# A change to a kernel

A Trainium2 kernel in Tile. Each change is traced through the code before it is run; then its result is given, and at the end why.

## The inputs

From the reference program:

~~~python
kernel_name = 'mk_adj_preln_d2_adj_128_7406d0'
~~~

The reference program's inputs, by name, type and shape:

~~~text
x: float32 [16, 1024, 128]
adj: float32 [16, 1024, 1024]
nodemask: int32 [16, 1024]
L0_gnn_Wq: float32 [128, 128]
L0_gnn_bq: float32 [128]
L0_gnn_Wk: float32 [128, 128]
L0_gnn_bk: float32 [128]
L0_gnn_Wv: float32 [128, 128]
L0_gnn_bv: float32 [128]
L0_gnn_Wo: float32 [128, 128]
L0_gnn_bo: float32 [128]
L1_gnn_Wr1: float32 [128, 128]
L1_gnn_Wx1: float32 [128, 128]
L1_gnn_b1: float32 [128]
L1_gnn_g1: float32 [128]
L1_gnn_be1: float32 [128]
L1_gnn_Wr2: float32 [128, 128]
L1_gnn_Wx2: float32 [128, 128]
L1_gnn_b2: float32 [128]
L1_gnn_g2: float32 [128]
L1_gnn_be2: float32 [128]
L1_gnn_Wr3: float32 [128, 128]
L1_gnn_Wx3: float32 [128, 128]
L1_gnn_b3: float32 [128]
L1_gnn_g3: float32 [128]
L1_gnn_be3: float32 [128]
L1_gnn_Wl: float32 [384, 128]
L1_gnn_bl: float32 [128]
~~~

## The kernel

This version passes the check below. Parts that the changes do not touch are left out, as marked.

~~~python
import math
from contextlib import ExitStack
from functools import partial
import concourse.bass as bass
import concourse.tile as tile
from concourse import mybir
from concourse.masks import make_identity, make_upper_triangular
from concourse._compat import with_exitstack
F32 = mybir.dt.float32
BF = mybir.dt.bfloat16
F16 = mybir.dt.float16
U8 = mybir.dt.uint8
I32 = mybir.dt.int32
AF = mybir.ActivationFunctionType
ALU = mybir.AluOpType
AX = mybir.AxisListType
PSUM = bass.MemoryType.PSUM
DRAM = bass.MemoryType.DRAM
P = 128
LN_EPS = 1e-5
BN_EPS = 1e-5
NORM_EPS = 1e-12
BIG = 1e30
ROUNDS = 7
def tri(k):
    return k * (k + 1) // 2
@with_exitstack
def swept(ctx: ExitStack, tc: tile.TileContext, t: dict, out: bass.AP, flag: bass.AP):
    nc = tc.nc
    x, adj, nodemask = t["x"], t["adj"], t["nodemask"]
    B, N, D = x.shape
    H = 8
    HD = D // H
    NB = N // P
    HB = NB // 2
    HN = N // 2
    const = ctx.enter_context(tc.tile_pool(name="const", bufs=1))
    dram = ctx.enter_context(tc.tile_pool(name="dram", bufs=1, space=DRAM))
    x1_d = [dram.tile([P, NB, D], F32, name=f"x1_d{b}") for b in range(B)]
    h0_d = [dram.tile([P, NB, D], F32, name=f"h0_d{b}") for b in range(B)]
    acc_d = [[dram.tile([P, NB, D], F32, name=f"acc_d{i}_{b}") for b in range(B)] for i in range(2)]
    aT_d = [[dram.tile([P, NB, HN], F32, name=f"aT_d{b}_{c}") for c in range(2)] for b in range(B)]
    ident = const.tile([P, P], F32, name="ident")
    make_identity(nc, ident)
    ident_bf = const.tile([P, P], BF, name="ident_bf")
    nc.vector.tensor_copy(ident_bf, ident)
    ones = const.tile([P, P], F32, name="ones")
    nc.vector.memset(ones, 1.0)
    ln_eps = const.tile([P, 1], F32, name="ln_eps")
    nc.vector.memset(ln_eps, LN_EPS)
    def bcast_vec(where, name):
        v = where.tile([P, D], F32, name=f"bc_{name}")
        nc.sync.dma_start(v, t[name].partition_broadcast(P))
        return v
    def mid(ap, n):
        return ap.unsqueeze(1).to_broadcast([P, n, ap.shape[-1]])
    def last(ap, d):
        return ap.unsqueeze(2).to_broadcast([P, ap.shape[-1], d])
    ones_bf = const.tile([P, P], BF, name="ones_bf")
    nc.vector.memset(ones_bf, 1.0)
    names = ["L0_gnn_bv", "L0_gnn_bo"] + [f"L1_gnn_b{i + 1}" for i in range(3)]
    bias3 = const.tile([P, len(names), D], BF, name="bias3")
    nc.vector.memset(bias3, 0.0)
    def biases():
        n = len(names)
        vecs = [shared.tile([1, n, D], F32, name=f"vecs{i}", tag="mr", bufs=4) for i in range(2)]
        for i, name in enumerate(names):
            nc.gpsimd.dma_start(vecs[0][:, i, :], t[name].rearrange("(o d) -> o d", o=1))
        pieces = [
            shared.tile([1, n, D], BF, name=f"pieces{i}", tag="xin" if i else "mr", bufs=3 if i else 4)
# ... lines 71 to 78 left out
        yield
    def start_with(ps_tile, i, rows=3):
        n = ps_tile.shape[1]
        nc.tensor.matmul(
            ps_tile.rearrange("p k d -> p (k d)"), ones_bf[:rows], bias3[:rows, i, :].unsqueeze(1).to_broadcast([rows, n, D]),
            start=True, stop=False,
        )
    mr_d = [dram.tile([P, NB, N], BF, name=f"mr_d{b}") for b in range(B)]
    kill = const.tile([P, B, NB], F32, name="kill")
    mf = const.tile([P, B * NB], F32, name="mf")
    shared = ctx.enter_context(tc.tile_pool(name="shared", bufs=1))
    def edges(L, b, c, queue, where):
        turn = ((L * B + b) * 2 + c) % 4
        aT = where.tile([P, NB, HN], F32, name=f"aT_{L}_{b}_{c}", tag=f"aT{turn}", bufs=1)
        queue.dma_start(aT, aT_d[b][c])
        mrs = []
        for h in range(2):
            mr = shared.tile([P, HB, HN], BF, name=f"mr_{L}_{b}_{c}_{h}", tag="mr", bufs=4)
            queue.dma_start(mr, mr_d[b][:, h * HB : (h + 1) * HB, c * HN : (c + 1) * HN])
            mrs.append(mr)
        return aT, mrs
    def masks(aT, mrs):
        def piece(h, j):
            part = aT[:, h * HB + j : h * HB + j + 2, :].rearrange("p j n -> p (j n)")
            nc.vector.scalar_tensor_tensor(
                part, mrs[h][:, j : j + 2, :].rearrange("p j n -> p (j n)"), 0.0, part, ALU.is_equal, ALU.mult
            )
        return [partial(piece, h, j) for h in range(2) for j in range(0, HB, 2)]
    mf2 = const.tile([P, B * NB], F32, name="mf2")
    bn_eps = const.tile([P, 1], F32, name="bn_eps")
    nc.vector.memset(bn_eps, BN_EPS)
    minus_half = const.tile([P, NB], F32, name="minus_half")
    nc.vector.memset(minus_half, -0.5)
    ps_s = ctx.enter_context(tc.tile_pool(name="ps_s", bufs=2, space=PSUM))
    ps_o = ctx.enter_context(tc.tile_pool(name="ps_o", bufs=1, space=PSUM))
    ps_m = ctx.enter_context(tc.tile_pool(name="ps_m", bufs=1, space=PSUM))
    ps_d = ctx.enter_context(tc.tile_pool(name="ps_d", bufs=1, space=PSUM))
    ahead = {}
    def first_part(p1):
        pool = p1.enter_context(tc.tile_pool(name="p1", bufs=2))
        one = p1.enter_context(tc.tile_pool(name="p1one", bufs=1))
        small = p1.enter_context(tc.tile_pool(name="p1small", bufs=4))
        xts = {}
        def load_x(b):
            if b < B and b not in xts:
                xts[b] = shared.tile([P, NB, D], F32, name=f"xt_{b}", tag="xin", bufs=3)
                nc.sync.dma_start(xts[b], x[b].rearrange("(k p) d -> p k d", p=P))
        turns = [(b, c, m) for b in range(B) for c in range(2) for m in range(NB)]
        tiles = {}
        def load(i, queue=nc.sync):
            if i >= len(turns):
                return
            b, c, m = turns[i]
            a = pool.tile([P, HB, P], F32, name=f"a_{b}_{c}_{m}", tag="a", bufs=3)
            queue.dma_start(
                a, adj[b, c * HN : (c + 1) * HN, m * P : (m + 1) * P].rearrange("(k p) m -> p k m", p=P)
            )
            tiles[i] = a
# ... lines 137 to 142 left out
        raw = pool.tile([P, 4, D], F32, name="raw", tag="kT")
        for i, name in enumerate(names):
            nc.sync.dma_start(raw[:, i, :], t[f"L0_gnn_{name}"])
        attn_w = one.tile([P, 4, D], F32, name="attn_w")
        wts = {name: attn_w[:, i, :] for i, name in enumerate(names)}
        bk = one.tile([P, 1], F32, name="bk")
        nc.sync.dma_start(bk, t["L0_gnn_bk"].rearrange("(d o) -> d o", o=1))
        own = one.tile([P, 2], F32, name="own")
# ... lines 151 to 156 left out
        bq = one.tile([P, 3], F32, name="bq")
        nc.sync.dma_start(bq[:, 2:3], t["L0_gnn_bq"].rearrange("(d o) -> d o", o=1))
        nr_i = shared.tile([B * NB, P], I32, name="nr_i", tag="ad", bufs=2)
        nc.sync.dma_start(nr_i, nodemask.rearrange("b (k p) -> (b k) p", p=P))
        def turn_weights():
            wps = ps_d.tile([P, 4, D], F32, name="wps", tag="d")
            for i in range(4):
                nc.tensor.transpose(wps[:, i, :], raw[:, i, :], ident)
            yield
            nc.vector.tensor_copy(attn_w, wps)
            nc.vector.tensor_tensor(bq[:, 0:2], own, bq[:, 2:3].to_broadcast([P, 2]), ALU.mult)
            yield
        def node_masks():
            nr_f = shared.tile([B * NB, P], F32, name="nr_f", tag="ad", bufs=2)
            nc.vector.tensor_copy(nr_f, nr_i)
            mps = ps_d.tile([P, 512], F32, name="mps", tag="d")
            nc.tensor.transpose(mps[:, : B * NB], nr_f, ident[: B * NB, : B * NB])
            nc.vector.tensor_copy(mf, mps[:, : B * NB])
            nc.vector.tensor_tensor(mf2, mf, mf, ALU.mult)
            nc.vector.tensor_scalar(
                kill.rearrange("p b k -> p (b k)"), mf, 0.0, -1e5, ALU.is_equal, ALU.mult
            )
        v1_both = shared.tile([P, 2, NB, H, 32], F32, name="v1_both", tag="aT2")
# ... lines 180 to 183 left out
        never = one.tile([P, P], BF, name="never")
        nc.vector.tensor_scalar(never, ident, -BIG, None, ALU.mult)
        signs = one.tile([P, NB, 2, B], F32, name="signs")
        zeros = one.tile([P, B * 2 * NB], F32, name="zeros")
        nothing = one.tile([P, 1], F32, name="nothing")
        nc.vector.memset(nothing, 0.0)
        eps8 = one.tile([P, 32], F32, name="eps8")
        nc.vector.memset(eps8, 0.0)
        nc.vector.memset(eps8[:, HD : HD + 1], 1e-8)
        rden = one.tile([P, B * 2, HB, H], BF, name="rden")
        def layer_norm_relu(dst, src, name, lo=0, hi=NB):
            st = shared.tile([P, NB, 6], F32, name=f"st_{name}_{lo}", tag="lnst", bufs=2)
            mv = shared.tile([P, NB, 2], F32, name=f"mv_{name}_{lo}", tag="lnmv", bufs=2)
# ... lines 197 to 203 left out
            rs = shared.tile([P, 2, NB], F32, name=f"rs_{name}_{lo}", tag="lnrs", bufs=2)
# ... lines 205 to 215 left out
        def prepare(b):
            yield False
            xt = xts.pop(b)
            h = shared.tile([P, NB, D], F32, name=f"h_{b}", tag="s", bufs=2)
            hT = shared.tile([P, N], F32, name=f"hT_{b}", tag="s", bufs=2)
            def turned(c, bank=(ps_m, "m")):
                pt = bank[0].tile([P, 512], F32, name=f"pt_{b}_{c}", tag=bank[1])
                for i in range(HB):
                    nc.tensor.transpose(pt[:, i * P : (i + 1) * P], h[:, c * HB + i, :], ident)
                yield "evict"
                nc.scalar.copy(hT[:, c * HN : (c + 1) * HN], pt[:, :HN])
            kT = pool.tile([P, N], F32, name=f"kT_{b}", tag="kT")
            def query(c, bank=(ps_m, "m")):
                pq = bank[0].tile([P, 512], F32, name=f"pq_{b}_{c}", tag=bank[1])
                nc.tensor.matmul(pq, wts["Wq"], hT[:, c * HN : (c + 1) * HN], start=True, stop=True)
                yield "evict"
                for g in range(2):
                    nc.scalar.activation(
                        qTs[c][:, g, :], pq, AF.Identity, bias=bq[:, g : g + 1], scale=own[:, g : g + 1]
                    )
            def key(c, bank=(ps_m, "m")):
                cc = slice(c * HN, (c + 1) * HN)
                pk = bank[0].tile([P, 512], F32, name=f"pk_{b}_{c}", tag=bank[1])
                nc.tensor.matmul(pk, wts["Wk"], hT[:, cc], start=True, stop=True)
                yield "evict"
                nc.scalar.activation(kT[:, cc], pk, AF.Identity, bias=bk)
            v1 = v1s[b % 2]
            def value(c, bank=(ps_m, "m")):
                pv = bank[0].tile([P, HB, D], F32, name=f"pv_{b}_{c}", tag=bank[1])
                start_with(pv, 0)
                for i in range(HB):
                    n = (c * HB + i) * P
                    nc.tensor.matmul(
                        pv[:, i, :], hT[:, n : n + P], wts["Wv"], start=False, stop=(i == HB - 1)
                    )
                yield "evict"
                nc.scalar.copy(
                    v1[:, c * HB : (c + 1) * HB, :, :HD], pv.rearrange("p k (h d) -> p k h d", d=HD)
                )
            if b == 0:
# ... lines 256 to 268 left out
                qTs = [pool.tile([P, 2, HN], F32, name=f"qT_{b}_0", tag="qT")]
# ... lines 270 to 276 left out
            else:
# ... lines 278 to 285 left out
                qTs = [pool.tile([P, 2, HN], F32, name=f"qT_{b}_0", tag="qT")]
# ... lines 287 to 293 left out
            qTs.append(pool.tile([P, 2, HN], F32, name=f"qT_{b}_1", tag="qT"))
            yield True
            yield from query(1)
        def conclude(b, c, acc, xt):
            yield False
            cx = small.tile([P, HB, H, HD], F32, name=f"cx_{b}_{c}", tag="cx", bufs=1)
            oTs = []
            for g in range(2):
                oT = small.tile([P, HN], F32, name=f"oT_{b}_{c}_{g}", tag="oT", bufs=2)
                nc.scalar.copy(oT, acc[g])
                oTs.append(oT)
            for g in range(2):
                yield True
                on = ps_m.tile([P, HB, 4, 32], F32, name=f"on_{b}_{c}_{g}", tag="m")
# ... lines 308 to 312 left out
                rd = small.tile([P, HB, 4], F32, name=f"rd_{b}_{c}_{g}", tag="rd", bufs=2)
# ... lines 314 to 319 left out
            pc = ps_m.tile([P, 512], F32, name=f"pc_{b}_{c}", tag="m")
# ... lines 321 to 325 left out
            cxT = small.tile([P, HN], F32, name=f"cxT_{b}_{c}", tag="oT", bufs=2)
            nc.scalar.copy(cxT, pc)
            yield True
            pr = ps_m.tile([P, HB, D], F32, name=f"pr_{b}_{c}", tag="m")
# ... lines 330 to 337 left out
            if c == 1:
                yield False
                nc.sync.dma_start(x1_d[b], xt)
                yield from layer_norm_relu(xt, xt, f"b{b}")
                nc.sync.dma_start(h0_d[b], xt)
        def begin_sage():
            yield False
            load_weights(0)
            load_weights(1)
            yield False
            fetch_h0(0)
            fetch_h0(1)
            for i in range(2):
                ys.append(shared.tile([P, NB, D + 1], F32, name=f"y_{i}", tag="xin", bufs=3))
                nc.gpsimd.memset(ys[i][:, :, D:], 1.0)
            hT = shared.tile([P, N], F32, name="h_0_0", tag="ad", bufs=2)
# ... lines 354 to 361 left out
        def fetch_first(b, queue):
            first_rows[b] = shared.tile([P, N], F32, name=f"ad_0_{b}", tag="mr", bufs=4)
            queue.dma_start(first_rows[b], adj[b, :P, :])
        beside = []
        def take_on(steps, at):
            beside.insert(at, [steps, next(steps)])
        def go_on_with(*kinds):
            for steps in beside[::-1] if kinds == ("first",) else beside:
                if steps[1] in kinds:
                    steps[1] = next(steps[0], None)
                    if steps[1] is None:
                        beside.remove(steps)
                    return
        def attention():
            late = None
            def values(acc, v1, m, g, es, ws):
                for j in range(4):
                    nc.tensor.matmul(
                        acc[g][32 * j : 32 * j + 32, :], v1[:, m, 2 * j + g, :],
                        ws[j // 2][:, j % 2, :], start=(m == 0), stop=False,
                    )
                for j in range(4):
                    nc.tensor.matmul(
                        acc[g][32 * j : 32 * j + 32, :], eps8,
                        es[j // 2][:, j % 2, :], start=False, stop=(m == NB - 1),
                    )
            def turn_over(i):
# ... lines 389 to 392 left out
                pa = ps_m.tile([P, 512], F32, name=f"pa_{b}_{c}_{m}", tag="m")
# ... lines 394 to 396 left out
                aT = pool.tile([P, 1, HN], F32, name=f"aT_{b}_{c}_{m}", tag="aT", bufs=3)
                nc.scalar.copy(aT[:, 0, :], pa)
                nc.sync.dma_start(aT_d[b][c][:, m, :], aT[:, 0, :])
                nomask = pool.tile([P, 4, HN], BF, name=f"nomask_{b}_{c}_{m}", tag="nomask", bufs=3)
                nc.scalar.activation(
                    nomask[:, 0, :], aT[:, 0, :], AF.Relu, bias=1.0, scale=-1e38, accum_out=zeros[:, i : i + 1]
                )
                for r in range(1, 4):
                    nc.sync.dma_start(nomask[: P - 32 * r, r, :], nomask[32 * r :, 0, :])
                    nc.sync.dma_start(nomask[P - 32 * r :, r, :], nomask[: 32 * r, 0, :])
                tiles[i] = (aT, nomask)
            first_turns = [turn_over(i) for i in range(2)]
            weights = turn_weights()
# ... lines 410 to 425 left out
            def scores(i, g):
                if made.get("of") == (i, g):
                    return made["scores"]
                b, c, m = turns[i]
                _, qTs, kT, _ = ready[b]
                nomask = tiles[i][1]
                mm = slice(m * P, (m + 1) * P)
                scs = [
                    ps_s.tile([P, 2, HN], F32, name=f"sc_{b}_{c}_{m}_{g}_{q}", tag="sc")
                    for q in range(2)
                ]
                for j in range(4):
                    for r in range(4):
                        rows, to = slice(32 * r, 32 * r + 32), 32 * ((r + j) % 4)
                        nc.tensor.matmul(
                            scs[j // 2][to : to + 32, j % 2, :], never[rows, rows], nomask[rows, j, :],
                            start=True, stop=False, tile_position=(32 * r, to),
                        )
                for j in range(4):
                    rows = slice(32 * j, 32 * j + 32)
                    nc.tensor.matmul(
                        scs[j // 2][:, j % 2, :], kT[rows, mm], qTs[c][rows, g, :],
                        start=False, stop=True, tile_position=(32 * j, 0),
                    )
                made["of"], made["scores"] = (i, g), scs
                return scs
            for i, (b, c, m) in enumerate(turns):
                if m == 0:
                    if c == 0:
                        xt, _, _, v1 = ready[b]
                    acc = [ps_o.tile([P, HN], F32, name=f"acc_{b}_{c}_{g}", tag=f"acc{g}") for g in range(2)]
# ... lines 457 to 464 left out
                for g in range(2):
                    scs = scores(i, g)
                    go_on_with(f"half {c}")
                    if g == 0:
# ... lines 469 to 480 left out
                    for q in range(2):
                        e = pool.tile([P, 2, HN], F32, name=f"e_{b}_{c}_{m}_{g}_{q}", tag="e", bufs=4)
                        nc.scalar.activation(e, scs[q], AF.Exp, scale=1.0 / math.sqrt(HD))
                        es.append(e)
                    go_on_with("evict by VectorE")
                    for q in range(2):
                        w = pool.tile([P, 2, HN], F32, name=f"w_{b}_{c}_{m}_{g}_{q}", tag="w", bufs=4)
# ... lines 488 to 490 left out
                    if m == 0 and g == 0 and i > 0:
                        take_on(conclude(*done), 1 if c == 0 else 0)
                        go_on_with(False)
                    go_on_with("evict")
                    if g == 0:
                        next(turning, None)
                    go_on_with(False)
                    if i + g + 1 < len(turns):
                        made["next"] = partial(scores, i + g, 1 - g)
# ... lines 500 to 505 left out
        upto = one.tile([P, P], BF, name="upto")
        make_upper_triangular(nc, upto, 1.0, diag=True)
        beyond = one.tile([P, P], BF, name="beyond")
        make_upper_triangular(nc, beyond, 1.0, diag=False)
        one_bf = one.tile([P, 1], BF, name="one_bf")
        nc.vector.memset(one_bf, 1.0)
        changed = one.tile([P, NB * B], F32, name="changed")
        MAGIC = 1.5 * 2.0**23
        def each(ap):
            return ap.unsqueeze(1).to_broadcast([P, B, P])
        def each_half(ap):
            return ap.unsqueeze(1).to_broadcast([P, B // 2, P])
        def twice(ap):
            return ap.unsqueeze(2).to_broadcast([P, B, 2])
        def over_rows(pairs):
            return pairs.unsqueeze(2).to_broadcast([P, B, P // 2, 2])
        def in_pairs(tile_):
            return tile_.rearrange("p b (i t) -> p b i t", t=2)
        def dilation():
            rks = [shared.tile([P, B // 2, N + 2], BF, name=f"rk{i}", tag=f"aT{i}") for i in range(2)]
            for rk in rks:
                nc.gpsimd.memset(rk[:, :, 0:2], 0)
            def rk(b, lo, hi):
                return rks[b // (B // 2)][:, b % (B // 2), lo:hi]
            blocks = {}
            def open_block(k):
                left = small.tile([P, B], F32, name=f"left_{k}", tag="left", bufs=2)
                right = signs[:, k, 1, :]
                if k == 0:
                    nc.vector.memset(left, 0.0)
                if k == NB - 1:
                    nc.vector.memset(right, 0.0)
                blocks[k] = (left, right, {}, {})
            def fetch(k, b):
                if k == 0:
                    if b not in first_rows:
                        fetch_first(b, nc.gpsimd)
                    blocks[0][2][b] = first_rows.pop(b)
                    return
                ad = shared.tile([P, N], F32, name=f"ad_{k}_{b}", tag="ad", bufs=2)
                nc.sync.dma_start(ad, adj[b, k * P : (k + 1) * P, :])
                blocks[k][2][b] = ad
# ... lines 548 to 567 left out
            def fetch_removed(k, b):
                if k > 0:
                    gl = shared.tile([P, N], BF, name=f"gl_{k}_{b}", tag="gl", bufs=2)
                    nc.sync.dma_start(gl[:, : k * P], mr_d[b][:, k, : k * P])
                    blocks[k][3][b] = gl
            def survive(k, b):
                if k > 0:
                    part = rk(b, 2, 2 + k * P)
                    nc.vector.scalar_tensor_tensor(
                        part, part, 0.0, blocks[k][3].pop(b)[:, : k * P], ALU.add, ALU.is_gt,
                        accum_out=blocks[k][0][:, b : b + 1],
                    )
            def last_two(k):
                for b in (B - 2, B - 1):
                    survive(k, b)
                    yield
# ... lines 584 to 592 left out
            for k in range(NB):
# ... lines 594 to 598 left out
                up = shared.tile([P, B, P], BF, name=f"up_{k}", tag="mr", bufs=4)
                go_on = shared.tile([P, B, P], BF, name=f"go_on_{k}", tag="mr", bufs=4)
# ... lines 601 to 606 left out
                w = shared.tile([P, B, P], F16, name=f"w_{k}", tag="mr", bufs=4)
# ... lines 608 to 619 left out
                valid = shared.tile([P, B, P], BF, name=f"valid_{k}", tag="mr", bufs=4)
                cs = small.tile([P, 6, B], F32, name=f"cs_{k}", tag="cs", bufs=2)
                total, most, half, onw, last1, prev = (cs[:, i, :] for i in range(6))
                for c, hb in enumerate(halves):
                    pd = ps_d.tile([P, B // 2, P], BF, name=f"pd_{k}_{c}", tag="d")
# ... lines 625 to 630 left out
                    else:
# ... lines 632 to 637 left out
                        end16 = small.tile([P, B, 2], F16, name=f"end16_{k}", tag="at16", bufs=2)
# ... lines 639 to 649 left out
                final = shared.tile([P, B, P], BF, name=f"final_{k}", tag="mr", bufs=4)
                nc.vector.tensor_tensor(in_pairs(final), in_pairs(w), over_rows(end16), ALU.is_equal)
                yield 1.3, 1
                hit = shared.tile([P, B, P], BF, name=f"hit_{k}", tag="mr", bufs=4)
                gone = vb = None
                parts = small.tile([P, 2, B], F32, name=f"parts_{k}", tag="parts", bufs=2)
# ... lines 656 to 659 left out
                for r in range(ROUNDS):
                    v = small.tile([P, 5, B], F32, name=f"v_{k}_{r}", tag="v", bufs=2)
# ... lines 662 to 676 left out
                    at16 = small.tile([P, B, 2], F16, name=f"at16_{k}_{r}", tag="at16", bufs=2)
                    nc.vector.scalar_tensor_tensor(at16, twice(high), -4096.0, twice(c), ALU.mult, ALU.add)
                    if r in full:
                        vb = small.tile([P, 2, B, 2], BF, name=f"vb_{k}_{r}", tag="vb", bufs=2)
# ... lines 681 to 688 left out
                    gone = ps_d.tile([P, 512], F32, name=f"gone_{k}_{r}", tag="d")
# ... lines 690 to 696 left out
                th = small.tile([P, 4, B], F32, name=f"th_{k}", tag="th", bufs=2)
# ... lines 698 to 717 left out
                for c, hb in enumerate(halves):
                    pd = ps_d.tile([P, B // 2, P], BF, name=f"pr_{k}_{c}", tag="d")
# ... lines 720 to 728 left out
                def known(b):
                    if k > 0 and b < B:
                        gms[b] = shared.tile([P, N], BF, name=f"gm_{k}_{b}", tag="gm", bufs=2)
                        nc.sync.dma_start(gms[b][:, :n0], mr_d[b][:, k, :n0])
                known(0)
                for i in range(B + 2):
                    b = i
                    if b < B:
                        wrs[b] = pool.tile([P, N], F16, name=f"wr_{k}_{b}", tag="wr", bufs=2)
# ... lines 738 to 741 left out
                    if 0 <= b:
                        pe = ps_d.tile([P, NB, P], BF, name=f"pe_{k}_{b}", tag="d")
                        for j in range(NB):
                            nc.tensor.transpose(pe[:, j, :], ers[b][:, j * P : (j + 1) * P], ident_bf)
                        ets[b] = pool.tile([P, NB, P], BF, name=f"et_{k}_{b}", tag="et", bufs=2)
# ... lines 747 to 752 left out
                    if 0 <= b < B:
                        er = ers[b] = pool.tile([P, N], BF, name=f"er_{k}_{b}", tag="er", bufs=3)
# ... lines 755 to 805 left out
        def judge():
            still = small.tile([P, 3], F32, name="still", bufs=1)
            nc.vector.tensor_reduce(still[:, 0:1], changed, AX.X, ALU.add)
            rd = rden.rearrange("p a i h -> p (a i h)")
            fits = pool.tile([P, B * NB * H], F32, name="fits", tag="kT")
# ... lines 811 to 820 left out
            pf = ps_m.tile([P, 512], F32, name="pf", tag="m")
            nc.tensor.matmul(pf[:, :2], ones, still[:, 0:2], start=True, stop=True)
            bad = small.tile([1, 2], F32, name="bad", bufs=1)
# ... lines 824 to 827 left out
    def bank(name, tag):
        if tag == "g":
            return ps_s.tile([P, 2, 512], F32, name=name, tag="sc")[:, 0, :]
        where, tag = banks[tag]
        return where.tile([P, 512], F32, name=name, tag=tag)
    places = [("Wr1", "Wx1", "Wr2", "Wx2"), ("Wr3", "Wx3", "Wl0", "Wl1"), ("Wl2", "bl")]
    wts = {}
    def load_weights(i):
        w4 = shared.tile([P, 4, D], F32, name=f"weights_{i}", tag="gl" if i < 2 else "gm", bufs=2)
        for j, name in enumerate(places[i]):
            wts[name] = w4[:, j, :]
            if name == "bl":
                nc.gpsimd.dma_start(wts[name], t["L1_gnn_bl"].partition_broadcast(P))
            elif name[:2] == "Wl":
                l = int(name[2])
                nc.gpsimd.dma_start(wts[name], t["L1_gnn_Wl"][l * P : (l + 1) * P, :])
            else:
                nc.gpsimd.dma_start(wts[name], t[f"L1_gnn_{name}"])
    ys = []
    def sums_so_far(L, b):
        prev = shared.tile([P, NB, D], F32, name=f"acc_{L}_{b}", tag="s", bufs=2)
        nc.gpsimd.dma_start(prev, x1_d[b] if L == 0 else acc_d[0][b])
        return prev
    def add_bias(b, prev):
        if b == 0:
            late["tb"] = shared.tile([P, NB, D], F32, name="tb", tag="xin", bufs=3)
        tb = late["tb"]
        for k0 in (0, HB):
            for k in range(k0, k0 + HB):
                nc.scalar.mul(tb[:, k, :], wts["bl"], mf[:, b * NB + k : b * NB + k + 1])
            yield
        nc.vector.tensor_tensor(prev, prev, tb, ALU.add)
        yield
    def output_part(L, b, c, hT, prev, tag):
        py = bank(f"py_{L}_{b}_{c}", tag).rearrange("p (k d) -> p k d", d=D)
# ... lines 863 to 875 left out
    def whole(steps):
        for _ in steps:
            pass
    h0s = {}
    def fetch_h0(b):
        if b < B:
            h0s[b] = shared.tile([P, NB, D], F32, name=f"h0in_{b}", tag="s", bufs=2)
            nc.gpsimd.dma_start(h0s[b], h0_d[b])
    def incoming_first(L, b, c, hT, tag="n"):
        pt = bank(f"ht_{b}_{c}", tag)
        for i in range(HB):
            nc.tensor.transpose(pt[:, i * P : (i + 1) * P], h0s[b][:, c * HB + i, :], ident)
        yield "evict"
        nc.scalar.copy(hT[:, c * HN : (c + 1) * HN], pt)
    def incoming(L, b, c, hT, affine):
        if L == 0:
            whole(incoming_first(L, b, c, hT))
        else:
            cc = slice(c * HN, (c + 1) * HN)
            nc.scalar.activation(hT[:, cc], hTs[b][:, cc], AF.Identity, bias=affine[:, 1:2], scale=affine[:, 0:1])
    def given(L, b, c, hT, tag="n"):
        pn = bank(f"pn_{L}_{b}_{c}", tag).rearrange("p (k d) -> p k d", d=D)
        for i in range(HB):
            n = (c * HB + i) * P
            nc.tensor.matmul(pn[:, i, :], hT[:, n : n + P], wts[f"Wr{L + 1}"], start=True, stop=True)
        yield "evict"
        nc.scalar.copy(ys[b % 2][:, c * HB : (c + 1) * HB, :D], pn)
    def nodes(L, b, c, hT, aT):
# ... lines 904 to 912 left out
        def evict():
            mine = late["pool"].tile([P, HB, D], F32, name=f"mine_{L}_{b}_{c}", tag="mine")
            nc.scalar.copy(mine, own)
            return mine
        mine = evict() if late else None
        pg = ps_s.tile([P, 2, 512], F32, name=f"pg_{L}_{b}_{c}", tag="sc")
# ... lines 919 to 936 left out
        o = pool.tile([P, HB, D], F32, name=f"o_{L}_{b}_{c}", tag="o")
# ... lines 938 to 943 left out
        sq = pool.tile([P, HB, D], F32, name=f"sq_{L}_{b}_{c}", tag="sq")
        nc.scalar.activation(sq, o, AF.Square)
        yield "scaled"
        f = small.tile([P, HB], F32, name=f"f_{L}_{b}_{c}", tag="f")
# ... lines 948 to 967 left out
    def fetch(i):
        if i < len(turns) and i not in ahead:
            ahead[i] = edges(*turns[i], nc.sync, shared if i % 4 < 3 else late["pool"])
    def go(steps, *names):
        for name in names:
            assert next(steps) == name
    late = {}
    hTs = []
    def move_in():
        late["pool"] = ctx.enter_context(tc.tile_pool(name="p2", bufs=2))
        fetch(3)
        for b in range(B):
            hTs.append(late["pool"].tile([P, N], F32, name=f"hT{b}", bufs=1))
        late["small"] = ctx.enter_context(tc.tile_pool(name="p2small", bufs=3))
        load_weights(2)
        norms = late["norms"] = late["small"].tile([P, 3, 2], F32, name="norms", bufs=1)
        for i in range(3):
            nc.gpsimd.dma_start(norms[:, i, 0:1], t[f"L1_gnn_g{i + 1}"].rearrange("(d o) -> d o", o=1))
            nc.gpsimd.dma_start(norms[:, i, 1:2], t[f"L1_gnn_be{i + 1}"].rearrange("(d o) -> d o", o=1))
        late["rdeg"] = late["small"].tile([P, B * NB], F32, name="rdeg", bufs=1)
    def new_stats(L):
        late["stats"] = late["small"].tile([P, 2 * B, 6], F32, name=f"stats{L}", tag="stats", bufs=2)
# ... lines 990 to 993 left out
    ):
# ... lines 995 to 997 left out
        nothing = lambda: None
        for L in range(3):
            if L > 0:
                new_stats(L)
                hT = shared.tile([P, N], F32, name=f"h_{L}_0", tag="ad", bufs=2)
# ... lines 1003 to 1008 left out
            for b in range(B):
                more = b + 1 < B
                if more:
                    hTn = shared.tile([P, N], F32, name=f"h_{L}_{b + 1}", tag="ad", bufs=2)
# ... lines 1013 to 1101 left out
            mv = late["small"].tile([P, 3], F32, name=f"mv{L}", tag="mv", bufs=2)
            nc.vector.bn_aggr(mv[:, 0:2], late["stats"])
            affine = late["small"].tile([P, 2], F32, name=f"affine{L}", tag="affine", bufs=2)
# ... lines 1105 to 1114 left out
        for i in range(B // 4):
            tile_ = (shared if i < 3 else late["pool"]).tile([P, 4, NB, D], F32, name=f"outs_{i}", tag=f"aT{i}", bufs=1)
# ... lines 1117 to 1120 left out
        def come(b):
            if b < B:
                hs[b] = shared.tile([P, N], F32, name=f"h_3_{b}", tag=("ad", "xin")[b % 2], bufs=2 + b % 2)
                for c in range(2):
                    incoming(3, b, c, hs[b], affine)
        def products(b):
            if b % 4 < 2:
                both = ps_s.tile([P, 2, 512], F32, name=f"py_3_{b}", tag="sc")
# ... lines 1129 to 1140 left out
        def add(b, k, py):
            nc.vector.scalar_tensor_tensor(
                outs[b // 4][:, b % 4, k, :], py, mf2[:, b * NB + k : b * NB + k + 1], outs[b // 4][:, b % 4, k, :],
                ALU.mult, ALU.add,
            )
        def leave(b, c):
            nc.sync.dma_start(
                out[b, c * HN : (c + 1) * HN].rearrange("(k p) d -> p k d", p=P),
                outs[b // 4][:, b % 4, c * HB : (c + 1) * HB, :],
            )
        def finish(b, tmp):
            part = outs[b // 4][:, b % 4, mine:, :]
            nc.vector.tensor_tensor(part, part, tmp, ALU.add)
            leave(b, 1)
        come(0)
        come(1)
        before = None
        for b in range(B):
# ... lines 1159 to 1165 left out
            tmp = late["pool"].tile([P, NB - mine, D], F32, name=f"tmp_{b}", tag="mine")
# ... lines 1167 to 1174 left out
def walked(ctx: ExitStack, tc: tile.TileContext, t: dict, out: bass.AP):
    nc = tc.nc
    x, adj, nodemask = t["x"], t["adj"], t["nodemask"]
    B, N, D = x.shape
    H = 8
    HD = D // H
    NB = N // P
    HB = NB // 2
    HN = N // 2
    NTRI = tri(NB)
    const = ctx.enter_context(tc.tile_pool(name="g_const", bufs=1))
    dram = ctx.enter_context(tc.tile_pool(name="g_dram", bufs=1, space=DRAM))
    x1_d = [dram.tile([P, NB, D], F32, name=f"x1_d{b}") for b in range(B)]
    h0_d = [dram.tile([P, NB, D], F32, name=f"h0_d{b}") for b in range(B)]
    acc_d = [[dram.tile([P, NB, D], F32, name=f"acc_d{i}_{b}") for b in range(B)] for i in range(2)]
    adjT_d = [[dram.tile([P, NB, HN], F32, name=f"adjT_d{b}_{c}") for c in range(2)] for b in range(B)]
    ident = const.tile([P, P], F32, name="ident")
    make_identity(nc, ident)
    ident_bf = const.tile([P, P], BF, name="ident_bf")
    nc.vector.tensor_copy(ident_bf, ident)
    ones = const.tile([P, P], F32, name="ones")
    nc.vector.memset(ones, 1.0)
    ln_eps = const.tile([P, 1], F32, name="ln_eps")
    nc.vector.memset(ln_eps, LN_EPS)
    def bcast_vec(where, name):
        v = where.tile([P, D], F32, name=f"bc_{name}")
        nc.sync.dma_start(v, t[name].partition_broadcast(P))
        return v
    def mid(ap, n):
        return ap.unsqueeze(1).to_broadcast([P, n, ap.shape[-1]])
    def last(ap, d):
        return ap.unsqueeze(2).to_broadcast([P, ap.shape[-1], d])
    bv_bc, bo_bc = bcast_vec(const, "L0_gnn_bv"), bcast_vec(const, "L0_gnn_bo")
    mh = ctx.enter_context(tc.tile_pool(name="g_mh", bufs=B))
    mtri = [mh.tile([P, NTRI * P], U8, name=f"mtri{b}", tag="mh") for b in range(B)]
    kill = const.tile([B, N], BF, name="kill")
    mf = const.tile([P, B * NB], F32, name="mf")
    with ExitStack() as p1:
        pool = p1.enter_context(tc.tile_pool(name="g_p1", bufs=2))
        one = p1.enter_context(tc.tile_pool(name="g_p1one", bufs=1))
        small = p1.enter_context(tc.tile_pool(name="g_p1small", bufs=4))
        ps_s = p1.enter_context(tc.tile_pool(name="g_ps_s", bufs=2, space=PSUM))
        ps_t = p1.enter_context(tc.tile_pool(name="g_ps_t", bufs=1, space=PSUM))
        ps_o = p1.enter_context(tc.tile_pool(name="g_ps_o", bufs=1, space=PSUM))
        ps_m = p1.enter_context(tc.tile_pool(name="g_ps_m", bufs=1, space=PSUM))
        nm_i = pool.tile([B, N], I32, name="nm_i", tag="xin")
        nc.sync.dma_start(nm_i, nodemask)
        nc.vector.tensor_scalar(kill, nm_i, 0.0, -1e5, ALU.is_equal, ALU.mult)
        nr_i = small.tile([B * NB, P], I32, name="nr_i", bufs=1)
        nc.sync.dma_start(nr_i, nodemask.rearrange("b (k p) -> (b k) p", p=P))
        nr_f = small.tile([B * NB, P], F32, name="nr_f", bufs=1)
        nc.vector.tensor_copy(nr_f, nr_i)
        mps = ps_m.tile([P, 512], F32, name="mps", tag="m")
# ... lines 1228 to 1230 left out
        for name in ("Wq", "Wk", "Wv", "Wo"):
            raw = small.tile([P, D], F32, name=f"raw_{name}", tag="cx", bufs=2)
            nc.sync.dma_start(raw, t[f"L0_gnn_{name}"])
            wps = ps_m.tile([P, 512], F32, name=f"wps_{name}", tag="m")
            nc.tensor.transpose(wps[:, :D], raw, ident)
            wts[name] = one.tile([P, D], F32, name=name)
            nc.vector.tensor_copy(wts[name], wps[:, :D])
        bq = one.tile([P, 1], F32, name="bq")
        bk = one.tile([P, 1], F32, name="bk")
        for name, v in (("bq", bq), ("bk", bk)):
            nc.sync.dma_start(v, t[f"L0_gnn_{name}"].rearrange("(d o) -> d o", o=1))
        own = one.tile([P, H], F32, name="own")
# ... lines 1243 to 1245 left out
        v1 = one.tile([P, NB, H, 32], F32, name="v1")
        nc.vector.memset(v1, 0.0)
        nc.vector.memset(v1[:, :, :, HD : HD + 1], 1.0)
        def layer_norm_relu(dst, src, name):
            st = small.tile([P, 3, NB], F32, name=f"st_{name}", tag="lnst", bufs=2)
# ... lines 1251 to 1253 left out
            sq = pool.tile([P, NB, D], F32, name=f"sq_{name}", tag="s", bufs=3)
# ... lines 1255 to 1261 left out
        def attention():
            for b in range(B):
                xt = pool.tile([P, NB, D], F32, name=f"xt_{b}", tag="xin")
                nc.sync.dma_start(xt, x[b].rearrange("(k p) d -> p k d", p=P))
                h = pool.tile([P, NB, D], F32, name=f"h_{b}", tag="s", bufs=3)
                layer_norm_relu(h, xt, f"a{b}")
                nc.gpsimd.tensor_tensor(xt, xt, mid(bo_bc, NB), ALU.add)
                hT = pool.tile([P, N], F32, name=f"hT_{b}", tag="nomask")
                for c in range(2):
                    pt = ps_m.tile([P, 512], F32, name=f"pt_{b}_{c}", tag="m")
# ... lines 1272 to 1275 left out
                qT = one.tile([P, N], F32, name=f"qT_{b}", tag="qT")
                kT = one.tile([P, N], F32, name=f"kT_{b}", tag="kT")
                for dst, w, v in ((qT, wts["Wq"], bq), (kT, wts["Wk"], bk)):
                    for c in range(2):
                        pq = ps_m.tile([P, 512], F32, name=f"pq_{b}_{c}", tag="m")
# ... lines 1281 to 1287 left out
                for c in range(2):
                    pv = ps_m.tile([P, 512], F32, name=f"pv_{b}_{c}", tag="m")
# ... lines 1290 to 1302 left out
                for k in range(NB):
                    at = pool.tile([P, N], F32, name=f"at_{b}_{k}", tag="at")
                    nc.sync.dma_start(at, adj[b, k * P : (k + 1) * P, :])
                    nomask = pool.tile([P, N], F32, name=f"nomask_{b}_{k}", tag="nomask")
                    nc.vector.tensor_scalar(nomask, at, 0.0, -BIG, ALU.is_equal, ALU.mult)
                    zs = small.tile([P, H], F32, name=f"zs_{b}_{k}", tag="zs")
                    qm = pool.tile([P, H, P], F32, name=f"qm_{b}_{k}", tag="qm")
# ... lines 1310 to 1312 left out
                    po = ps_o.tile([P, 2, P], F32, name=f"po_{b}_{k}", tag="po")
                    for hh in range(H):
                        g, r = hh // 4, 32 * (hh % 4)
                        sc = ps_s.tile([P, N], F32, name=f"sc_{b}_{k}_{hh}", tag="sc")
# ... lines 1317 to 1324 left out
                        s = pool.tile([P, N], F32, name=f"s_{b}_{k}_{hh}", tag="s", bufs=3)
                        mn = small.tile([P, 1], F32, name=f"mn_{b}_{k}_{hh}", tag="mn")
# ... lines 1327 to 1333 left out
                        pt = ps_t.tile([P, NB, P], F32, name=f"pw_{b}_{k}_{hh}", tag="pw")
                        for j in range(NB):
                            nc.tensor.transpose(pt[:, j, :], s[:, j * P : (j + 1) * P], ident)
                        wT = pool.tile([P, NB, P], F32, name=f"wT_{b}_{k}_{hh}", tag="wT")
# ... lines 1338 to 1343 left out
                    oT = small.tile([P, 2, P], F32, name=f"oT_{b}_{k}", tag="oT", bufs=2)
                    nc.scalar.copy(oT, po)
                    on = ps_m.tile([P, H, 32], F32, name=f"on_{b}_{k}", tag="m")
# ... lines 1347 to 1350 left out
                    den = small.tile([P, H], F32, name=f"den_{b}_{k}", tag="den")
# ... lines 1352 to 1355 left out
                    cx = small.tile([P, D], F32, name=f"cx_{b}_{k}", tag="cx", bufs=2)
# ... lines 1357 to 1359 left out
                    pc = ps_m.tile([P, 512], F32, name=f"pc_{b}_{k}", tag="m")
                    nc.tensor.transpose(pc[:, :P], cx, ident)
                    cxT = small.tile([P, P], F32, name=f"cxT_{b}_{k}", tag="cxT", bufs=2)
                    nc.scalar.copy(cxT, pc[:, :P])
                    pr = ps_m.tile([P, 512], F32, name=f"pr_{b}_{k}", tag="m")
# ... lines 1365 to 1367 left out
                h0 = pool.tile([P, NB, D], F32, name=f"h0_{b}", tag="s", bufs=3)
# ... lines 1369 to 1371 left out
        def dilation():
            dg = one.tile([B, P, P + 2], U8, name="dg")
            nc.vector.memset(dg, 0)
            for k in range(NB):
                n0 = k * P
                n1 = n0 + P
                rk = one.tile([P, B, N + 1], U8, name=f"rk_{k}", tag="rk")
                nc.vector.memset(rk[:, :, 0:1], 0)
                cnt = small.tile([P, 2, B], F32, name=f"cnt_{k}", tag="cnt", bufs=2)
                nc.vector.memset(cnt, 0.0)
                low = slice(tri(k) * P, tri(k) * P + n0)
                for b in range(B):
                    ad = pool.tile([P, N], F32, name=f"ad_{k}_{b}", tag="rows", bufs=3)
# ... lines 1385 to 1400 left out
                pc = ps_m.tile([P, 512], F32, name=f"pcnt_{k}", tag="m")
                for i in range(2):
                    nc.tensor.transpose(pc[:B, i * P : (i + 1) * P], cnt[:, i, :], ident)
                left = small.tile([B, P], F32, name=f"left_{k}", tag="left", bufs=2)
                nc.vector.tensor_scalar(left, pc[:B, :P], 2.0, 1.0, ALU.mult, ALU.add)
                right = small.tile([B, P], F32, name=f"right_{k}", tag="right", bufs=2)
# ... lines 1407 to 1409 left out
                th = small.tile([B, 3, P], F32, name=f"th_{k}", tag="th", bufs=2)
                for n in range(P):
                    w = small.tile([B, P + 1], F32, name=f"w_{k}_{n}", tag="w", bufs=2)
# ... lines 1413 to 1415 left out
                    z = small.tile([B, 1], F32, name=f"z_{k}_{n}", tag="z")
# ... lines 1417 to 1419 left out
                    y = small.tile([B, 1], F32, name=f"y_{k}_{n}", tag="y")
# ... lines 1421 to 1436 left out
                pth = ps_m.tile([P, 512], F32, name=f"pth_{k}", tag="m")
                for i in range(3):
                    nc.tensor.transpose(pth[:, i * B : (i + 1) * B], th[:, i, :], ident[:B, :B])
                thn = small.tile([P, 3, B], F32, name=f"thn_{k}", tag="thn", bufs=2)
# ... lines 1441 to 1443 left out
                for b in range(B):
                    wr = pool.tile([P, N], F32, name=f"wr_{k}_{b}", tag="rows", bufs=3)
# ... lines 1446 to 1454 left out
                    er = pool.tile([P, N], BF, name=f"er_{k}_{b}", tag="er")
# ... lines 1456 to 1459 left out
                    pe = ps_m.tile([P, NB, P], BF, name=f"pe_{k}_{b}", tag="m")
# ... lines 1461 to 1477 left out
    const = ctx.enter_context(tc.tile_pool(name="g_const2", bufs=1))
    wts = {}
    for name in ("Wr1", "Wx1", "Wr2", "Wx2", "Wr3", "Wx3"):
        wts[name] = const.tile([P, D], F32, name=name)
        nc.sync.dma_start(wts[name], t[f"L1_gnn_{name}"])
    wl = const.tile([P, 3, D], F32, name="wl")
# ... lines 1484 to 1486 left out
    bn_eps = const.tile([P, 1], F32, name="bn_eps")
    nc.vector.memset(bn_eps, BN_EPS)
    deg = const.tile([P, B * NB, 2], F32, name="deg")
    nc.vector.memset(deg, 0.0)
    rdeg = const.tile([P, B * NB], F32, name="rdeg")
    mf2 = const.tile([P, B * NB], F32, name="mf2")
    nc.vector.tensor_tensor(mf2, mf, mf, ALU.mult)
    pool = ctx.enter_context(tc.tile_pool(name="g_p2", bufs=2))
    small = ctx.enter_context(tc.tile_pool(name="g_p2small", bufs=3))
    ps = ctx.enter_context(tc.tile_pool(name="g_p2ps", bufs=1, space=PSUM))
    hs = [None] * B
    def dilated(b, c):
        aT = pool.tile([P, NB, HN], F32, name=f"aT0_{b}_{c}", tag="aT", bufs=3)
        for i in range(c * HB, (c + 1) * HB):
            ad = pool.tile([P, N], F32, name=f"adj_{b}_{i}", tag="ad", bufs=3)
# ... lines 1502 to 1504 left out
            if i + 1 < NB:
                pm = ps.tile([P, NB, P], BF, name=f"pm_{b}_{i}", tag="m")
# ... lines 1507 to 1518 left out
            pt = ps.tile([P, NB, P], F32, name=f"pt_{b}_{i}", tag="t")
# ... lines 1520 to 1525 left out
    def transposed(h, name):
        hT = pool.tile([P, N], F32, name=f"hT_{name}", tag="hT")
        for c in range(2):
            pt = ps.tile([P, 512], F32, name=f"phT_{name}_{c}", tag="m")
            for i in range(HB):
                nc.tensor.transpose(pt[:, i * P : (i + 1) * P], h[:, c * HB + i, :], ident)
            nc.scalar.copy(hT[:, c * HN : (c + 1) * HN], pt[:, :HN])
        return hT
    def output_part(L, b, hT):
        prev = pool.tile([P, NB, D], F32, name=f"acc_{L}_{b}", tag="acc")
        nc.sync.dma_start(prev, x1_d[b] if L == 0 else acc_d[L - 1][b])
        cols = slice(b * NB, (b + 1) * NB)
        if L == 0:
            tb = pool.tile([P, NB, D], F32, name=f"tb_{b}", tag="h0in")
            nc.gpsimd.tensor_tensor(tb, mid(bl_bc, NB), last(mf[:, cols], D), ALU.mult)
            nc.gpsimd.tensor_tensor(prev, prev, tb, ALU.add)
        for c in range(2):
            py = ps.tile([P, HB, D], F32, name=f"py_{L}_{b}_{c}", tag="y")
# ... lines 1544 to 1546 left out
            yt = pool.tile([P, HB, D], F32, name=f"yt_{L}_{b}_{c}", tag="yt")
# ... lines 1548 to 1555 left out
    def normalised(L, b, gr):
        h = hs[b]
        nc.vector.tensor_tensor(h, h, mid(gr, NB), ALU.mult)
        nc.gpsimd.tensor_tensor(h, h, mid(vec[f"be{L + 1}"], NB), ALU.add)
        return h
    mbf = {}
    gr = None
    for L in range(3):
        wr, wx, bias = wts[f"Wr{L + 1}"], wts[f"Wx{L + 1}"], vec[f"b{L + 1}"]
        psum_m = ps.tile([P, HB * D], F32, name=f"psum_m{L}", tag="stat")
        for b in range(B):
            cols = slice(b * NB, (b + 1) * NB)
            if L == 0:
                h = pool.tile([P, NB, D], F32, name=f"h0in_{b}", tag="h0in")
                nc.sync.dma_start(h, h0_d[b])
                mbf[b] = pool.tile([P, NTRI * P], BF, name=f"mbf_{b}", tag="mbf", bufs=1)
# ... lines 1572 to 1577 left out
            else:
                aTs = []
                for c in range(2):
                    aT = pool.tile([P, NB, HN], F32, name=f"aT_{L}_{b}_{c}", tag="aT", bufs=3)
# ... lines 1582 to 1587 left out
            gT = pool.tile([P, N], F32, name=f"gT_{L}_{b}", tag="gT")
            for c in range(2):
                pg = ps.tile([P, 512], F32, name=f"pg_{L}_{b}_{c}", tag="g")
# ... lines 1591 to 1595 left out
            if L == 0:
                hs[b] = mh.tile([P, NB, D], F32, name=f"hs{b}", tag="mh")
            for c in range(2):
                pa = ps.tile([P, HB, D], F32, name=f"pa_{L}_{b}_{c}", tag="a")
                pb = ps.tile([P, HB, D], F32, name=f"pb_{L}_{b}_{c}", tag="b")
# ... lines 1601 to 1605 left out
                o = pool.tile([P, HB, D], F32, name=f"o_{L}_{b}_{c}", tag="o")
# ... lines 1607 to 1609 left out
                sq = pool.tile([P, HB, D], F32, name=f"sq_{L}_{b}_{c}", tag="sq")
                nc.scalar.activation(sq, o, AF.Square)
                f = small.tile([P, HB], F32, name=f"f_{L}_{b}_{c}", tag="f")
# ... lines 1613 to 1627 left out
        mean = small.tile([P, D], F32, name=f"mean{L}", tag="mean", bufs=1)
        nc.vector.tensor_reduce(mean, psum_m.rearrange("p (k d) -> p d k", d=D), AX.X, ALU.add)
        nc.vector.tensor_scalar(mean, mean, 1.0 / (B * N), None, ALU.mult)
        psum_v = ps.tile([P, HB * D], F32, name=f"psum_v{L}", tag="stat")
        for b in range(B):
            nc.vector.tensor_tensor(hs[b], hs[b], mid(mean, NB), ALU.subtract)
            for c in range(2):
                sq = pool.tile([P, HB, D], F32, name=f"vq_{L}_{b}_{c}", tag="sq")
# ... lines 1636 to 1643 left out
        gr = small.tile([P, D], F32, name=f"gr{L}", tag="gr", bufs=2)
# ... lines 1645 to 1652 left out
def adj_attention_then_dilated_sage(ctx: ExitStack, tc: tile.TileContext, t: dict, out: bass.AP):
    nc = tc.nc
    flags = ctx.enter_context(tc.tile_pool(name="flags", bufs=1))
    flag = flags.tile([1, 1], I32, name="flag")
    swept(tc, t, out, flag)
    again = nc.values_load(
        flag[0:1, 0:1], min_val=0, max_val=1, skip_runtime_bounds_check_because="a comparison: 0 or 1"
    )
    with tc.If(again > 0):
        walked(tc, t, out)
def kernel(**inputs):
# ... lines 1664 to 1668 left out
    for name, a in inputs.items():
        a = np.ascontiguousarray(a)
        arrays[f"in_{name}"] = a
        aps[name] = nc.dram_tensor(f"in_{name}", a.shape, mybir.dt.from_np(a.dtype), kind="ExternalInput").ap()
    out = nc.dram_tensor("out_0", inputs["x"].shape, F32, kind="ExternalOutput").ap()
# ... lines 1674 to 1678 left out
~~~

## The check

Each version is built for the chip and then run in the instruction-level simulator with its race detector on. The run must end, and the outputs must be finite and agree with the reference within bounds. A version can fail by a data race, a semaphore race, a deadlock, NaN or inf, wrong values, a read of memory that it has not written, or a refusal by the build. The simulator fills memory that was never written with NaN and refuses most reads of bytes that still belong to an earlier tile. Tile gives a tile its slot at its first write; tiles of one tag take their slots in the order in which the code first writes them, while other ready work may be reordered; a deadlock over slots is found when the kernel is built.

## Change 1, to the kernel above

~~~diff
--- before.py
+++ after.py
@@ -429,24 +429,25 @@
                 b, c, m = turns[i]
                 _, qTs, kT, _ = ready[b]
                 nomask = tiles[i][1]
-                mm = slice(m * P, (m + 1) * P)
                 scs = [
                     ps_s.tile([P, 2, HN], F32, name=f"sc_{b}_{c}_{m}_{g}_{q}", tag="sc")
                     for q in range(2)
                 ]
-                for j in range(4):
-                    for r in range(4):
-                        rows, to = slice(32 * r, 32 * r + 32), 32 * ((r + j) % 4)
+                for q in range(4):
+                    for j in range(4):
+                        rows, to = slice(32 * j, 32 * j + 32), 32 * ((q + j) % 4)
                         nc.tensor.matmul(
-                            scs[j // 2][to : to + 32, j % 2, :], never[rows, rows], nomask[rows, j, :],
-                            start=True, stop=False, tile_position=(32 * r, to),
+                            scs[j // 2][to : to + 32, j % 2, :], never[rows, rows], nomask[rows, q, :],
+                            start=True, stop=False, tile_position=(32 * j, to),
                         )
-                for j in range(4):
-                    rows = slice(32 * j, 32 * j + 32)
-                    nc.tensor.matmul(
-                        scs[j // 2][:, j % 2, :], kT[rows, mm], qTs[c][rows, g, :],
-                        start=False, stop=True, tile_position=(32 * j, 0),
-                    )
+                for q in range(4):
+                    for j in range(4):
+                        rows, to = slice(32 * j, 32 * j + 32), 32 * ((q + j) % 4)
+                        nc.tensor.matmul(
+                            scs[j // 2][to : to + 32, j % 2, :],
+                            kT[rows, m * P + to : m * P + to + 32], qTs[c][rows, g, :],
+                            start=False, stop=True, tile_position=(32 * j, to),
+                        )
                 made["of"], made["scores"] = (i, g), scs
                 return scs
             for i, (b, c, m) in enumerate(turns):
~~~

### Trace

1. The diff has one hunk, inside `scores(i, g)`.
- `mm` is removed; its only printed use was `kT[rows, mm]` in the old score loop.
- Mask loop: the names become `q` (outer) and `j` (inner). Row tile `32*j` now writes `scs[j // 2][to : to + 32, j % 2, :]` and reads `nomask[rows, q, :]`.
- Score loop: 4 matmuls with 128 output partitions become 16 with 32, reading `kT[rows, m*P + to : m*P + to + 32]` at `tile_position=(32*j, to)`.
- Touched: PSUM tag "sc" (`ps_s`, bufs=2), `never`, `nomask`, `kT`, `qTs`. No pool, tag, tile shape or semaphore line changes.

2. Shapes and banks. `nc.scalar.copy(aT[:, 0, :], pa)` is the telling line, with `pa` of `[P, 512]` and `aT` of `[P, 1, HN]`. So HN = 512, N = 1024, NB = 8. `wts["Wq"]` is `[P, D]` and is transposed against the 128-wide `ident`, so D = 128 and HD = 16. Each `sc` tile is `[P, 2, 512]` fp32, 4 KiB per partition, two banks of 2 KiB. `scs[j // 2][:, j % 2, :]` is therefore one whole bank; call it bank j, j = 0..3. Allocation is the same as before.

3. What `nomask[:, r, :]` holds. The writers are `dma_start(nomask[: P - 32*r, r, :], nomask[32*r :, 0, :])` and `dma_start(nomask[P - 32*r :, r, :], nomask[: 32*r, 0, :])`. So `nomask[p, r] = nomask[(p + 32r) mod 128, 0]`. Slots 1..3 are written on all 128 partitions, slot 0 by the Relu activation. The set of (rows, slot) pairs read is all 16 in both versions, so no new bytes of `nomask` are read.

4. Does the new mask land on the right partitions? `never[rows, rows]` is the 32×32 diagonal block of `-BIG * ident`, so the output partition `to + t` gets `-BIG * nomask[32j + t, q]`, which is `-BIG * nomask[(32(j + q) + t) mod 128, 0]`. With `to = 32*((q + j) % 4)` this equals `-BIG * nomask[to + t, 0]`.
- q=0, j=0: rows 0:32, slot 0, bank 0, partitions 0:32, source rows 0:32.
- q=0, j=3: rows 96:128, slot 0, bank 3, partitions 96:128, source rows 96:128.
- q=1, j=3: rows 96:128, slot 1, `to` = 0, bank 3, partitions 0:32; slot 1 at 96+t holds row (128+t) mod 128 = t.
- q=2, j=1: rows 32:64, slot 2, `to` = 96, bank 1; source rows 96:128.
- q=3, j=3: rows 96:128, slot 3, `to` = 64, bank 3; source rows (192+t) mod 128 = 64+t.
For fixed j, q = 0..3 takes `to` through all four quadrants, so each bank is fully written with the same mask as before.

5. Do the four `start=True` matmuls in one bank wipe each other's bits? The Trainium skill, "PSUM — Partial Sum Buffer", states that a first matmul clears the written-bits of its bank only on the 32-partition quadrants it writes, and that groups in different quadrants of one bank are independent. Each mask matmul writes 32 partitions from 0, 32, 64 or 96 and all 512 columns. The 16 pairs (bank j, quadrant `to`/32) are distinct: bank j gets (q + j) % 4 for four different q. Each pair has exactly one `start=True` write, which sets the bits on all its columns.

6. Score values. Old: `out[p, n] = sum over k in rows of kT[k, m*P + p] * qT[k, g, n]` into bank j, p = 0..127. New: `out[to + t, n] = sum of kT[k, m*P + to + t] * qT[k, g, n]`, same `rows`, same bank j. These are the same terms cut into four partition blocks.
- m=0, q=0, j=0: `kT[0:32, 0:32]` to bank 0, partitions 0:32.
- m=3, q=2, j=1: `to` = 96, `kT[32:64, 480:512]` to bank 1, partitions 96:128.
- m=7, q=3, j=0: `to` = 96, `kT[0:32, 992:1024]`, ending at N = 1024, in bounds.
- m=7, q=3, j=3: `to` = 64, `kT[96:128, 960:992]`.
The union of columns is the old `mm` range, so `key(c)` remains the writer of every byte read.

7. Accumulation order. Each (bank, quadrant) receives one `start=True, stop=False` matmul from the first nest and one `start=False, stop=True` from the second. The whole first nest is traced before the second. The Trainium skill, "TensorE: Matmul & The Clock Gate", states that matmuls start and complete in program order. Writes to one tile region keep their write-after-write order on that queue, so the score adds onto set bits. No `start=True` falls between a quadrant's mask and its score within the same bank and quadrant.

8. Can two row tiles write one bank at once? This is the pair that queue order alone does not separate. In both new nests the row tile is `32*j` and the bank is j, so bank 0 is written only from rows 0:32, bank 1 from 32:64, bank 2 from 64:96, bank 3 from 96:128. Writes that share a bank share the row tile and differ in column tile on disjoint partitions, which the PSUM page allows. Banks 0 and 1 are one tile with two row tiles, but they are separate banks. The old mask loop sent four row tiles into each bank; the new index removes that mixing.

9. Tile positions and operands. The TensorE page requires the row position to match the start partition of `lhsT` and `rhs`, and the column position to match the output's start partition. `kT[rows, ...]` and `qTs[c][rows, g, :]` start at `32*j`; the output starts at `to`; `tile_position=(32*j, to)` agrees. The stationary operand is 32×32 fp32 in SBUF, the moving operand 32×512 fp32, the output 512 fp32 columns, one bank. On column tiling of fp32 operands in particular the Trainium skill does not say. In the printed code `values` writes 32-partition outputs from fp32 operands but with 128 rows, so the 32×32 fp32 form with a nonzero column position is new and stays a small open risk of refusal.

10. Neighbours. The readers are `nc.scalar.activation(e, scs[q], AF.Exp, ...)`, whole tile, after all writers traced; Tile derives the waits from the tile's access history, now with 8 score writes per tile. On slot reuse, the first write to `scs[0]` is q=0, j=0 and to `scs[1]` is q=0, j=2, so tiles of tag "sc" are still first written in order 0, 1. Both slots must be free by the third matmul; they are released by the Exp activations of the previous call, which depend on no matmul of this call.

11. Names. The comprehension's `q` is local to it, and the loop `q` is local to `scores`, so the `q` of `attention` is untouched. Parts of `attention` and `turn_over` are left out and are not guessed at; `scores` is printed whole and has no remaining use of `mm`.

12. Weighing. Values, coverage, written-bits and bounds all match the old result (steps 4 to 7). The riskiest new access is the 16 tiled score writes into shared banks; `scs[j // 2][to : to + 32, j % 2, :]` with `tile_position=(32 * j, to)` closes it by giving each bank a single row tile. The residual risks, in order, are a build refusal of the fp32 32×32 tile, then a bank conflict flagged against matmuls before or after this call. The version is expected to pass.

Verdict before the run: it passes the check (chance of passing: 85 in 100).

### Result

The version passed the check. It also gave the right result on a Trainium2 chip.

## Why change 1 passed

A near version failed with a data race:

~~~text
PsumBankConflict: PSUM bank conflict (core 0): PE WRITE(sc_0_0_0_0_0_392) and the earlier PE WRITE(sc_0_0_0_0_0_392) both use PSUM bank 1, partitions 32-63, and nothing orders them: the earlier instruction is PE instruction #28 and engine PE is only synchronized with PE instructions through #18. PSUM collision: two Tensor Engine matmuls from different row tiles (stationary operands at SBUF partitions 0 and 32, tiling mode 32x32) write the same PSUM bank quadrant (partitions 32-63 and 32-63) without ordering. The PE array runs different row tiles of one tiling mode concurrently; on trn2 this is NRT error 1004 (PSUM_COLLISION) at 4 or more fp32 columns per matmul and silently wrong sums at 1-2 [cut]
~~~

From that version to this one:

~~~diff
--- before.py
+++ after.py
@@ -434,10 +434,10 @@
                     for q in range(2)
                 ]
-                for j in range(4):
-                    for r in range(4):
-                        rows, to = slice(32 * r, 32 * r + 32), 32 * ((r + j) % 4)
+                for q in range(4):
+                    for j in range(4):
+                        rows, to = slice(32 * j, 32 * j + 32), 32 * ((q + j) % 4)
                         nc.tensor.matmul(
-                            scs[j // 2][to : to + 32, j % 2, :], never[rows, rows], nomask[rows, j, :],
-                            start=True, stop=False, tile_position=(32 * r, to),
+                            scs[j // 2][to : to + 32, j % 2, :], never[rows, rows], nomask[rows, q, :],
+                            start=True, stop=False, tile_position=(32 * j, to),
                         )
                 for q in range(4):
~~~

The new score loop cuts each score matmul into 32×32 tiles, the same tiling mode as the mask matmuls. Each bank quadrant now takes two such writes, a mask and a score. The rule comes from the message and from the Trainium skill, "PSUM — Partial Sum Buffer": writes from different row tiles of one tiling mode into one bank and quadrant collide unless ordered. The AWS guide quoted on that page is stricter than the message: different row tiles may not access one bank at the same time, whatever the quadrant.

This version meets both forms. Both loops write `scs[j // 2][to : to + 32, j % 2, :]` at `tile_position=(32 * j, to)`, so each bank has one row tile. Reading `nomask[rows, q, :]` keeps the mask aligned with `to`.

The near version kept `tile_position=(32 * r, to)`. Its mask write at j=1, r=0 goes from row tile 0 to partitions 32-63 of `scs[0][:, 1, :]`. The score write at q=0, j=1 goes to the same place from row tile 32. This is likely the pair reported: bank 1, partitions 32-63, operands at 0 and 32.

The `r` loop also stands in the kernel before change 1, which passed. There its four row tiles hit four different quadrants of a bank. The score matmuls wrote 128 partitions, a different tiling mode, which likely kept them outside the rule.

The trace in hindsight. The forecast was right. Step 8 decided it by tying each bank to row tile `32*j` in both nests.

Step 8 is false in one clause: writes sharing a bank "differ in column tile on disjoint partitions". Each bank takes 8 writes, 2 per quadrant, and a mask and its score share partitions. The common row tile protects that pair.

Step 7's "keep their write-after-write order on that queue" is false in general. The message shows queue order leaves different row tiles of one tiling mode unordered on one bank quadrant.

Step 10's claim about what releases the "sc" slots rested partly on left-out lines of `attention`.

The result settles step 9's doubt: the fp32 32×32 tile built and was right on the chip. No conflict with neighbouring matmuls was reported.

To carry over. When a change splits a matmul into the tiling mode of another matmul that accumulates in the same PSUM region, list the row tile of every writer per bank and quadrant, across both loops. Two different row tiles of one tiling mode on one bank quadrant are not ordered by the TensorE queue.
